# A change to a kernel

A Trainium2 kernel in raw Bass. Each change is traced through the code before it is run; then its result is given, and at the end why.

## The inputs

The reference program's inputs, by name, type and shape:

~~~text
L0_attn_x: float32 [16, 256, 128]
L0_attn_h_filter: float32 [4, 128]
L0_attn_g_filter: float32 [4, 128]
L0_attn_h_synth: float32 [4, 128]
L0_attn_g_synth: float32 [4, 128]
L0_attn_norm_gamma: float32 [128]
L0_attn_norm_beta: float32 [128]
L0_ffn_ln1_w: float32 [4, 128]
L0_ffn_ln2_w: float32 [4, 128]
L0_ffn_wq: float32 [4, 128, 1024]
L0_ffn_wk: float32 [4, 128, 256]
L0_ffn_wv: float32 [4, 128, 256]
L0_ffn_wo: float32 [4, 1024, 128]
L0_ffn_wr: float32 [4, 128, 8]
L0_ffn_wg: float32 [4, 8, 128, 256]
L0_ffn_wu: float32 [4, 8, 128, 256]
L0_ffn_wd: float32 [4, 8, 256, 128]
L0_c: float32 [16, 128]
L0_wmod: float32 [128, 768]
~~~

## The kernel

This version passes the check below. Parts that the changes do not touch are left out, as marked.

~~~python
from contextlib import ExitStack
import numpy as np
import concourse.bass as bass
from concourse import mybir
F32 = mybir.dt.float32
F32R = mybir.dt.float32r
BF16 = mybir.dt.bfloat16
U32 = mybir.dt.uint32
ALU = mybir.AluOpType
ACT = mybir.ActivationFunctionType
AX = mybir.AxisListType.X
P = 128
B, S, C = 16, 256, 128
NT = B * S // P
ST = S // P
L, NH, NKV, HD, FF, NE = 4, 16, 4, 64, 256, 8
TAPS = 4
LH = 8
EPS = 1e-5
ATTN_EPS = 1e-6
NEG = -8.0e9
# ... lines 22 to 28 stand in the diff
    ang = (pos[:, None] * inv).astype(np.float32)
    emb = np.concatenate([ang, ang], axis=-1)
    cos, sin = np.cos(emb).astype(np.float32), np.sin(emb).astype(np.float32)
    sin[:, :HD // 2] *= -1.0
# ... lines 33 to 47 stand in the diff
    def take(self, *shape):
        n = int(np.prod(shape))
        ap = self.t[:, self.at:self.at + n]
        self.at += n
        assert self.at <= self.size, self.at
        if len(shape) == 2:
            ap = ap.rearrange("p (a b) -> p a b", a=shape[0])
        if len(shape) == 3:
            ap = ap.rearrange("p (a b c) -> p a b c", a=shape[0], b=shape[1])
        return ap
def bass_program(nc, I, out):
    ctx = ExitStack()
    with ctx:
        ARENA_AT, SIZE = 20480, 52200
        arena = Arena(nc.alloc_sbuf_tensor_at("arena", [P, SIZE], F32, offset=ARENA_AT), SIZE)
        def take_f32r(name, *shape):
            n = int(np.prod(shape))
            arena.at += -arena.at % 8
            t = nc.alloc_sbuf_tensor_at(name, [P, n], F32R, offset=ARENA_AT + 4 * arena.at)
            arena.take(n)
            return Arena(t, n).take(*shape)
        sel_exp = ctx.enter_context(nc.sbuf_tensor("sel_exp", [3 * NE, NE * P], BF16))
        comb_parts = ctx.enter_context(nc.sbuf_tensor("comb_parts", [P, 4, 3 * NE], BF16))
        combT = ctx.enter_context(nc.sbuf_tensor("combT", [3 * NE, PAIR], BF16))
        ident_bf = ctx.enter_context(nc.sbuf_tensor("ident_bf", [P, P], BF16))
        psum = ctx.enter_context(nc.psum_tensor("psum", [P, 8, 512], F32))
        sems = {}
        def sem(name):
            if name not in sems:
                sems[name] = ctx.enter_context(nc.semaphore(name))
            return sems[name]
# ... lines 79 to 81 left out
        consts = arena.take(K_END)
        ident = consts[:, K_ID:K_ID + P]
# ... lines 84 to 96 stand in the diff
        done_flags = arena.take(16)
        arena.at += -arena.at % 8
# ... lines 99 to 104 left out
        arena.at = before_moe_w
# ... lines 106 to 111 left out
        rows = arena.take(5, C)
# ... lines 113 to 134 left out
        arena.at = at_q
        xc_a = arena.take(NT, C)
        arena.at = at_q
        syn = arena.take(B, S)
        arena.at = at_q
        sq2 = arena.take(NT, C)
        sq = x
        arena.at = shared
        hT = arena.take(S)
        after_hT = arena.at
        xs = arena.take(ST, C)
        z = arena.take(ST, C)
# ... lines 147 to 159 stand in the diff
        negmax = arena.take(4, 8)
        rowsum = arena.take(4, 8)
# ... lines 162 to 173 stand in the diff
        junk2 = arena.take(4, C)
        ms2 = arena.take(4)
# ... lines 176 to 191 left out
        RING = 4
# ... lines 193 to 199 left out
        arena.at = SIZE - 3 * NE * FF - 8
        assert arena.at >= max(experts_end, attention_end)
        w_hi = [take_f32r(f"w{m}_hi", NE * FF) for m in range(3)]
        arena.at = before_moe_w
# ... lines 204 to 215 left out
        def _(sp):
            def load(dst, src, name):
                sp.dma_start(dst, src).then_inc(sem(name), 16)
# ... lines 219 to 224 left out
            for q, n in enumerate(["h_filter", "g_filter", "h_synth", "g_synth"]):
                load(filt[:, q, :], I[n + "_T"], "filt_in")
            for q, n in enumerate(["L0_attn_norm_gamma", "L0_attn_norm_beta"]):
                load(gamma_beta[0:B, q, :], I[n].rearrange("(a c) -> a c", a=1).partition_broadcast(B), "rows_in")
            load(sel_seq[0:B].rearrange("p b m -> p (b m)"), I["sel_seq"], "rows_in")
            load(lnw[:, 0, :], I["ln1_T"], "small_in")
# ... lines 231 to 240 stand in the diff
                sp.dma_start(wu, I["L0_ffn_wu"][d].rearrange("l e h f -> (l h) e f")).then_inc(sem("wmoe_in"), 16)
                wdv = I["L0_ffn_wd"][d].rearrange("l e (f p) n -> (l p) e f n", p=P)
                for f in range(2):
                    sp.dma_start(wd[:, :, f, :], wdv[:, :, f, :]).then_inc(sem("wmoe_in"), 16)
                sp.dma_start(wr, I["L0_ffn_wr"][d].rearrange("l h n -> (l h) n")).then_inc(sem("wmoe_in"), 16)
# ... lines 246 to 248 left out
            with sp.Fori(0, L - 1) as l:
                phase_done(sp, 1 + 2 * l)
                attn_weights(l + 1)
                phase_done(sp, 2 + 2 * l)
                moe_weights(l + 1)
            ov = out.rearrange("b (t p) c -> p (b t) c", p=P)
            for q in range(4):
# ... lines 256 to 299 stand in the diff
        def all_pairs(eng, l, experts):
            experts(l * NP_, 0, 0, True, False)
# ... lines 302 to 306 left out
        def _(pe):
            T = nc.tensor
# ... lines 309 to 314 left out
            for b in range(B):
# ... lines 316 to 320 left out
                for t in range(ST):
                    mm = T.transpose(psum[:, b % 2, t * P:(t + 1) * P], xc_a[:, b * ST + t, :], ident)
# ... lines 323 to 343 left out
            for g in range(8):
                mm = T.transpose(psum[:, 4 + g // 4, (g % 4) * P:(g % 4 + 1) * P],
# ... lines 346 to 348 left out
            for b in range(B):
                r = slice(64 * (b % 2), 64 * (b % 2) + 64)
                bank = [6, 7][b // 8] if b % 2 == 0 else [0, 1][b // 8]
                mm = T.matmul(psum[:, bank, (b // 2 % 4) * P:(b // 2 % 4 + 1) * P], q_tok[r, b // 2, :], v_tok[r, b // 2, :],
# ... lines 353 to 358 left out
            for b in range(B):
                mm = T.matmul(psum[:, 4 + b // 8, (b % 8) * 64:(b % 8 + 1) * 64], zmat[:, b, :], qf[:, b, :],
                              start=True, stop=True)
            mm.then_inc(sem("numden_mm"), 1)
            for b in range(B):
                pe.wait_ge(sem("syn_ready"), 1)
                if b >= 4:
                    pe.wait_ge(sem("yt_copied"), b - 3)
                bank = [0, 1, 6, 7][b % 4]
# ... lines 368 to 389 stand in the diff
                    bank_is_free(i + 1)
# ... lines 391 to 403 stand in the diff
                    mm.then_inc(sem("t_full"), 1)
                weigh(q, 0, n)
                weigh(q, 2, n).then_inc(sem("o_full"), 1)
            def weigh(q, i, n):
                pe.wait_ge(sem("t_free"), 1 + n + i + 2)
                c0 = 128 * i
                def head(h, tile):
# ... lines 411 to 419 stand in the diff
                head(0, 1)
                return head(1, 1)
            def turn_h(sg, n, k, started):
                pe.wait_ge(sem("z_ready"), 1 + sg + 1)
                if started:
                    pe.wait_ge(sem("t_free"), 1 + t_waited(n, k))
# ... lines 426 to 449 stand in the diff
                for t in range(ST):
# ... lines 451 to 474 stand in the diff
                for t in range(ST):
                    for c in range(NH // 2):
# ... lines 477 to 490 stand in the diff
                if not first:
# ... lines 492 to 505 stand in the diff
                        prepare(l * NP_, q - 2, False, sg)
                        attend(4 * sg + q, q, n + T_LAST[q], T_LAST[q])
                    k = s_place(S_END, True)
                    project_out(sg, k, s_waited(sg, k))
            PREP_AT_PE = {2: 0, 4: 1, 8: 2, 10: 3, 11: 4, 12: 5, 13: 6, 14: 7, 15: 8}
            OWN_AT_PE = {0: 9, 1: 10}
            def prepare(pg, step, running=True, last_sg=None):
                if step == 0:
                    pe.wait_ge(sem("z2_ready"), 1 + pg + 1)
                    if not running:
                        pe.wait_ge(sem("s_free"), 1 + s_index(last_sg, s_place(S_HEAD[3] + 3, True)) + 1)
                    pe.wait_ge(sem("comb_bc_ready"), 1 + NE * pg - (1 if running else 0))
                    for t in range(4):
                        mm = T.transpose(psum[:, prep_bank(running, 0), t * P:(t + 1) * P], z2[:, t, :], ident)
                    mm.then_inc(sem("h2T_mm"), 1)
                if step == 1:
                    pe.wait_ge(sem("h2T_ready"), pg + 1)
                    pe.wait_ge(sem("comb_bc_ready"), 1 + NE * pg)
                    for t in range(4):
                        mm = T.matmul(psum[:, prep_bank(running, 1), t * NE:(t + 1) * NE], h2T[:, t * P:(t + 1) * P], wr,
                                      start=True, stop=True)
                    mm.then_inc(sem("logits_mm"), 1)
                if step == 2:
                    pe.wait_ge(sem("comb_ready"), pg + 1)
                    for t in range(4):
                        mm = T.transpose(psum[0:3 * NE, 6, t * 64:(t + 1) * 64].bitcast(BF16), comb_parts[:, t, :],
# ... lines 532 to 584 left out
            with pe.Fori(0, L) as l:
# ... lines 586 to 598 stand in the diff
                    prepare(l * NP_, step, False)
# ... lines 600 to 602 left out
        def _(act):
            A = nc.scalar
            act.wait_ge(sem("pool_const"), 2)
            for name in ACT_FROM_ONE:
                A.copy(done_flags[:, 0:1], done_flags[:, 5:6]).then_inc(sem(name), 1)
                act.wait_ge(sem(name), 1)
            act.wait_ge(sem("c_in"), 16)
            A.activation(scT, cT, ACT.Silu).then_inc(sem("silu_c"), 1)
# ... lines 611 to 640 left out
            def exps(qg, q):
                act.wait_ge(sem("negmax_ready"), qg + 1)
                for k in range(8):
                    i, t = k // 2, k % 2
                    a = probs[:, q, i, 0:P] if t == 0 else probs[:, q, i, P:3 * P]
                    ins = A.activation(a, a, ACT.Exp, bias=negmax[:, q, k:k + 1], accum_out=rowsum[:, q, k:k + 1])
                ins.then_inc(sem("exp_done"), 1)
            def copy_probs(q, n, k):
                for i in range(4):
                    act.wait_ge(sem("t_full"), n + i + 1)
                    A.copy(probsT[:, 4 * (q % 2) + i, :], psum[:, t_bank(k + i), 0:3 * P]).then_inc(sem("t_free"), 1)
            def copy_h(n, k):
# ... lines 653 to 672 stand in the diff
                    c = bass.ds(s * W_PIECE, W_PIECE)
                    A.copy(w_hi[m][:, c], w_all[m][:, c]).then_inc(sem("w_hi_ready"), 1)
            def sequence(l, s, first, last):
                sg = l * B + s
                n = t_index(sg, 0)
                new = T_LAST if last else T_NEW
                if not first:
                    copy_probs(2, n + T_OLD[2], T_OLD[2])
                exps(4 * sg, 0)
                if not first:
                    copy_probs(3, n + T_OLD[3], T_OLD[3])
                exps(4 * sg + 1, 1)
# ... lines 685 to 696 stand in the diff
                    prepare(l * NP_, 0, 0, False)
                    for q in (2, 3):
                        copy_probs(q, n + T_LAST[q], T_LAST[q])
                    prepare(l * NP_, 1, 0, False)
            PREP_AT_ACT = {3: 0, 5: 1, 11: 3, 12: 4, 13: 5, 14: 6, 15: 7}
            OWN_AT_ACT = {0: 8, 1: 9, 2: 10}
            def prepare(pg, step, par, running=True):
                if step == 0:
                    act.wait_ge(sem("h2T_mm"), pg + 1)
                    A.mul(h2_hi[:, par, :], psum[:, prep_bank(running, 0), :], lnw_now[:, 1:2])
                    A.mul(h2T, psum[:, prep_bank(running, 0), :], lnw_now[:, 1:2]).then_inc(sem("h2T_ready"), 1)
# ... lines 708 to 742 left out
            with act.Fori(0, L) as l:
# ... lines 744 to 755 stand in the diff
                for step in range(3, 8):
                    prepare(l * NP_, step, 0)
                all_pairs(act, l, experts)
                A.copy(done_flags[:, 0:1], done_flags[:, 5:6]).then_inc(sem("phase_end"), 1)
        @block.gpsimd
        def _(pool):
            G = nc.gpsimd
            G.dma_start(sel_exp[:, :], I["sel_exp"]).then_inc(sem("sel_exp_in"), 16)
            G.memset(minus_half, -0.5).then_inc(sem("pool_const"), 1)
            G.memset(done_flags[:, 5:8], 0.0).then_inc(sem("pool_const"), 1)
# ... lines 766 to 769 left out
            for a, n in ((hp, S), (low1, S // 2), (high1, S // 2), (low2, S // 4), (high2, S // 4)):
                G.memset(a[:, :, 0:1], 0.0)
                ins = G.memset(a[:, :, n + 1:a.shape[-1]], 0.0)
# ... lines 773 to 779 left out
            G.memset(done_flags[:, 1:2], 0.0).then_inc(sem("phase_end"), 1)
            def load_x(sg, s):
                pool.wait_ge(sem("z_ready"), 1 + sg)
                G.tensor_tensor(done_flags[:, 6:7], done_flags[:, 7:8], done_flags[:, 7:8], ALU.add)
                G.tensor_copy(xs, x[:, bass.ds(s * ST, ST), :]).then_inc(sem("xs_ready"), 1)
            def root(sg):
                pool.wait_ge(sem("ms_ready"), sg + 1)
                G.tensor_tensor(rstd, ms, minus_half[:, 0:ST], ALU.pow).then_inc(sem("rstd_ready"), 1)
            def normalise(qg, q):
                pool.wait_ge(sem("rinv_ready"), qg + 1)
                r = rinv[:, q, :].rearrange("p (i t) -> p i t", t=2)
                for t in range(2):
# ... lines 792 to 807 stand in the diff
                if not first:
                    normalise(4 * sg - 1, 3)
                if not last:
                    root(sg + 1)
                normalise(4 * sg, 0)
                if last:
                    prepare(l * NP_, 0, 0)
# ... lines 815 to 821 stand in the diff
            def prepare(pg, p, step):
                if step == 0:
                    pool.wait_ge(sem("z2_ready"), 1 + pg)
                    G.tensor_tensor(done_flags[:, 6:7], done_flags[:, 7:8], done_flags[:, 7:8], ALU.add)
                    G.tensor_copy(xs2, x[:, bass.ds(p * 4, 4), :]).then_inc(sem("xs2_ready"), 1)
                if step == 1:
                    pool.wait_ge(sem("ms2_ready"), pg + 1)
                    G.tensor_tensor(rstd2, ms2, minus_half[:, 0:4], ALU.pow).then_inc(sem("rstd2_ready"), 1)
# ... lines 830 to 840 left out
            with pool.Fori(0, L) as l:
                phase_done(pool, 2 * l)
                pool.wait_ge(sem("small_in"), 32)
                for j in range(2):
                    ins = G.tensor_copy(lnw_now[:, j:j + 1], lnw[:, j, bass.ds(l, 1)])
# ... lines 846 to 855 stand in the diff
                G.memset(done_flags[:, 1:2], 0.0).then_inc(sem("phase_end"), 1)
        @block.vector
        def _(dve):
            V = nc.vector
            class Steps:
                def __init__(self, base):
                    self.base, self.n = base, 0
                def __call__(self, ins):
                    ins.then_inc(sem("dve_step"), 1)
# ... lines 865 to 1011 left out
            def mean_square(sg):
                dve.wait_ge(sem("xs_ready"), sg + 1)
                for t in range(ST):
                    ins = V.tensor_tensor_reduce(junk[:, t, :], xs[:, t, :], xs[:, t, :], 1.0 / C, EPS, ALU.mult, ALU.add,
                                                 ms[:, t:t + 1])
                ins.then_inc(sem("ms_ready"), 1)
            def scale_rows(sg):
                dve.wait_ge(sem("rstd_ready"), sg + 1)
                for t in range(ST):
# ... lines 1021 to 1056 stand in the diff
            def copy_v(n):
                dve.wait_ge(sem("s_full"), n + 1)
                V.tensor_copy(v.rearrange("p t c -> p (t c)"), psum[:, s_bank(S_V), :]).then_inc(sem("s_free"), 1)
            def mask_and_max(sg, q, first, last):
                for i in range(4):
                    k = s_place(S_HEAD[q] + i, last)
                    n = s_index(sg, k, first)
                    dve.wait_ge(sem("s_full"), n + 1)
# ... lines 1065 to 1069 left out
                                           rowmax[:, q, 2 * i + 1:2 * i + 2]).then_inc(sem("s_free"), 1)
                dve.wait_ge(sem("s_free"), 1 + n + 1)
                V.tensor_scalar(negmax[:, q, :], rowmax[:, q, :], -1.0, None, ALU.mult) \
                    .then_inc(sem("negmax_ready"), 1)
            def invert(qg, q):
                dve.wait_ge(sem("exp_done"), qg + 1)
                V.reciprocal(rinv[:, q, :], rowsum[:, q, :]).then_inc(sem("rinv_ready"), 1)
            def copy_o(qg, q):
                dve.wait_ge(sem("o_full"), qg + 1)
                V.tensor_copy(oT[:, 2 * q:2 * q + 2, :].rearrange("p a b -> p (a b)"), psum[:, O_BANK, :]) \
                    .then_inc(sem("o_free"), 1)
            def update_x(sg, s, k, n):
                dve.wait_ge(sem("s_full"), n + 1)
                xv = x[:, bass.ds(s * ST, ST), :]
                V.tensor_tensor(xv, xv, psum[:, s_bank(k), 0:S].rearrange("p (t c) -> p t c", t=ST), ALU.add) \
# ... lines 1085 to 1095 stand in the diff
                    c = bass.ds(s * W_PIECE, W_PIECE)
                    V.tensor_tensor(w_lo[m][:, c], w_all[m][:, c], w_hi[m][:, c].bitcast(F32), ALU.subtract) \
                        .then_inc(sem("w_lo_ready"), 1)
            def sequence(l, s, first, last):
                sg = l * B + s
                mask_and_max(sg, 0, first, last)
                if not first:
                    invert(4 * sg - 1, 3)
                    copy_o(4 * sg - 2, 2)
                if not last:
                    mean_square(sg + 1)
                mask_and_max(sg, 1, first, last)
                invert(4 * sg, 0)
                if not last:
                    scale_rows(sg + 1)
                if not first:
                    copy_o(4 * sg - 1, 3)
                copy_v(s_index(sg, S_V, first))
                invert(4 * sg + 1, 1)
                if not first:
                    update_x(sg - 1, s - 1, S_OUT, s_index(sg, S_OUT))
                if not last:
                    low_h_rows(sg + 1, t_index(sg, T_H))
                else:
                    prepare(l * NP_, 0, 0)
                mask_and_max(sg, 2, first, last)
# ... lines 1122 to 1133 stand in the diff
                    invert(4 * sg + 3, 3)
                    copy_o(4 * sg + 2, 2)
                    prepare(l * NP_, 5, 0)
                    prepare(l * NP_, 2, 0, False)
                    copy_o(4 * sg + 3, 3)
                    k = s_place(S_END, True)
                    update_x(sg, s, k, s_index(sg, k))
                    prepare(l * NP_, 3, 0)
            PREP_STEPS = 15
            def prepare(pg, part, par, running=True):
                st = Steps(STEPS0 + pg * PREP_STEPS)
                if part == 0:
                    dve.wait_ge(sem("xs2_ready"), pg + 1)
                    for t in range(4):
                        ins = V.tensor_tensor_reduce(junk2[:, t, :], xs2[:, t, :], xs2[:, t, :], 1.0 / C, EPS,
# ... lines 1149 to 1151 left out
                if part == 1:
                    dve.wait_ge(sem("rstd2_ready"), pg + 1)
                    for t in range(4):
                        ins = V.tensor_scalar(z2[:, t, :], xs2[:, t, :], rstd2[:, t:t + 1], None, ALU.mult)
# ... lines 1156 to 1227 left out
            with dve.Fori(0, L) as l:
                phase_done(dve, 2 * l)
# ... lines 1230 to 1242 stand in the diff
                prepare(l * NP_, 4, 0)
                all_pairs(dve, l, experts)
# ... lines 1245 to 1247 left out
            for q in range(4):
                xq = seqs(x)[:, q * NQ:(q + 1) * NQ]
                gq = gb_rows[:, q * NQ:(q + 1) * NQ, :].rearrange("p b (a c) -> p b a c", a=1)
                V.tensor_tensor(xq, xq, gq.broadcast_to([P, NQ, ST, C]), ALU.mult).then_inc(sem("out_gated"), 1)
                dve.wait_ge(sem("out_gated"), q + 1)
                V.tensor_tensor(seqs(x1)[:, q * NQ:(q + 1) * NQ], seqs(x1)[:, q * NQ:(q + 1) * NQ], xq, ALU.add) \
                    .then_inc(sem("out_ready"), 1)
def kernel(**inputs):
    import concourse.bacc as _bacc
# ... lines 1257 to 1270 stand in the diff
        a = np.ascontiguousarray(a)
        arrays["in_" + n] = a
        aps[n] = nc.dram_tensor("in_" + n, a.shape, mybir.dt.from_np(a.dtype), kind="ExternalInput").ap()
    out = nc.dram_tensor("out_0", (B, S, C), F32, kind="ExternalOutput").ap()
# ... lines 1275 to 1277 left out
~~~

## The check

Each version is built for the chip and then run in the instruction-level simulator with its race detector on. The run must end, and the outputs must be finite and agree with the reference within bounds. A version can fail by a data race, a semaphore race, a deadlock, NaN or inf, wrong values, a read of memory that it has not written, or a refusal by the build. The simulator fills memory that was never written with NaN and refuses most reads of bytes that still belong to an earlier tile.

## Change 1, to the kernel above

~~~diff
--- before.py
+++ after.py
@@ -22,7 +22,8 @@
 SCALE = HD ** -0.5
 PAIR = 2 * S
 NP_ = B * S // PAIR
-K_ID, K_MASK, K_COS, K_SIN, K_BD, K_IOTA, K_END = 0, 128, 384, 512, 640, 768, 776
+QK_COLS = 2 * (NH + NKV) * HD
+K_ID, K_MASK, K_BD, K_IOTA, K_COS, K_SIN, K_END = 0, 128, 384, 512, 520, 776, 1032
 def shape_constants():
     pos = np.arange(S, dtype=np.float32)
     inv = (1.0 / np.float32(10000.0) ** (np.arange(0, HD, 2, dtype=np.float32) / np.float32(HD))).astype(np.float32)
@@ -33,15 +34,23 @@
     k = np.zeros((P, K_END), np.float32)
     k[:, K_ID:K_ID + P] = np.eye(P)
     k[:, K_MASK + P:K_MASK + 2 * P] = np.where(np.tril(np.ones((P, P))) > 0, 0.0, NEG)
-    for t in range(ST):
-        k[:, K_COS + t * HD:K_COS + (t + 1) * HD] = cos[t * P:(t + 1) * P]
-        k[:, K_SIN + t * HD:K_SIN + (t + 1) * HD] = sin[t * P:(t + 1) * P]
+    k[:, K_COS:K_COS + S] = np.concatenate([cos, cos], axis=1).T
+    k[:, K_SIN:K_SIN + S] = np.concatenate([sin, sin], axis=1).T
     g = np.arange(P) // LH
     k[:, K_BD:K_BD + P] = g[:, None] == g[None, :]
     k[:, K_IOTA:K_IOTA + NE] = np.arange(NE)
     sel_seq = np.repeat(np.eye(B, dtype=np.float32), P, axis=1)
     sel_exp = np.repeat(np.tile(np.eye(NE, dtype=np.float32), (3, 1)), P, axis=1)
     return k, sel_seq, sel_exp
+def head_blocks(w):
+    n = w.shape[-1] // HD
+    r = n // NKV
+    lead = w.shape[:-1]
+    order = w.reshape(*lead, NKV // 2, 2, r, HD)
+    return np.swapaxes(order, -3, -2).reshape(*lead, n * HD)
+def other_half(w):
+    lead = w.shape[:-1]
+    return w.reshape(*lead, w.shape[-1] // HD, 2, HD // 2)[..., ::-1, :].reshape(w.shape)
 class Arena:
     def __init__(self, tensor, size):
         self.t, self.size, self.at = tensor, size, 0
@@ -84,13 +93,14 @@
         mask = consts[:, K_MASK:K_MASK + 2 * P]
         blockdiag = consts[:, K_BD:K_BD + P]
         iota8 = consts[:, K_IOTA:K_IOTA + NE]
+        cosT = consts[:, K_COS:K_COS + S]
+        sinT = consts[:, K_SIN:K_SIN + S]
         lnw = arena.take(2, L)
         lnw_now = arena.take(2)
         minus_half = arena.take(NT)
         arena.at += -arena.at % 8
         at_wq = arena.at
-        wq = arena.take(NH * HD)
-        wk = arena.take(NKV * HD)
+        wqk = arena.take(QK_COLS)
         wv = arena.take(NKV * HD)
         wo = arena.take(NH // 2, C)
         wr = arena.take(NE)
@@ -147,13 +157,12 @@
         junk = arena.take(ST, C)
         ms = arena.take(ST)
         rstd = arena.take(ST)
-        qk_raw = arena.take(5, 512)
-        rope_b = arena.take(4, 512)
-        qr = arena.take(ST, NH * HD)
-        kr = arena.take(ST, NKV * 2 * HD)
+        ROPE_RING = 3
+        own_part = arena.take(ROPE_RING, 512)
+        turned_part = arena.take(ROPE_RING, 512)
+        QKT = [arena.take(2 + NH // 2, S)]
         next_qk_end = arena.at
-        QT = arena.take(NH // 2, S)
-        KT = arena.take(2, NKV, S)
+        QKT.append(arena.take(2 + NH // 2, S))
         v = arena.take(ST, NKV * HD)
         probs = arena.take(4, 4, 3 * P)
         rowmax = arena.take(4, 8)
@@ -162,12 +171,12 @@
         rinv = arena.take(4, 8)
         probsT = arena.take(8, 3 * P)
         oT = arena.take(NH // 2, S)
-        wq_hi = take_f32r("wq_hi", NH * HD)
+        wqk_hi = take_f32r("wqk_hi", QK_COLS)
         h_hi = take_f32r("h_hi", S)
         h_lo = take_f32r("h_lo", S)
         attention_end = arena.at
         arena.at = at_wq
-        wq_lo = take_f32r("wq_lo", NH * HD)
+        wqk_lo = take_f32r("wqk_lo", QK_COLS)
         arena.at = after_hT
         xs2 = arena.take(4, C)
         z2 = arena.take(4, C)
@@ -231,10 +240,9 @@
             load(lnw[:, 1, :], I["ln2_T"], "small_in")
             def attn_weights(l):
                 d = bass.ds(l, 1) if not isinstance(l, int) else slice(l, l + 1)
-                sp.dma_start(wq, I["L0_ffn_wq"][d].rearrange("l h n -> (l h) n")).then_inc(sem("wattn_in"), 16)
-                sp.dma_start(wk, I["L0_ffn_wk"][d].rearrange("l h n -> (l h) n")).then_inc(sem("wattn_in"), 16)
+                sp.dma_start(wqk, I["wqk"][d].rearrange("l h n -> (l h) n")).then_inc(sem("wattn_in"), 16)
                 sp.dma_start(wv, I["L0_ffn_wv"][d].rearrange("l h n -> (l h) n")).then_inc(sem("wattn_in"), 16)
-                sp.dma_start(wo, I["L0_ffn_wo"][d].rearrange("l (c p) n -> (l p) c n", p=P)).then_inc(sem("wattn_in"), 16)
+                sp.dma_start(wo, I["wo_blocks"][d].rearrange("l (c p) n -> (l p) c n", p=P)).then_inc(sem("wattn_in"), 16)
             def moe_weights(l):
                 d = bass.ds(l, 1) if not isinstance(l, int) else slice(l, l + 1)
                 sp.dma_start(wg, I["L0_ffn_wg"][d].rearrange("l e h f -> (l h) e f")).then_inc(sem("wmoe_in"), 16)
@@ -256,44 +264,39 @@
                 sp.wait_ge(sem("out_ready"), q + 1)
                 sp.dma_start(ov[:, q * 8:(q + 1) * 8, :], x1[:, q * 8:(q + 1) * 8, :]).then_inc(sem("out_written"), 16)
             sp.wait_ge(sem("out_written"), 64)
-        N_ATTN_W, N_MOE_W = 4 * 16, 5 * 16
+        N_ATTN_W, N_MOE_W = 3 * 16, 5 * 16
         S_BANK, T_BANK, O_BANK = 0, 4, 7
-        S_PER, T_PER = NH + 7, NH + 7
-        S_HEAD = {0: 0, 1: 4, 2: 10, 3: 19}
-        S_V, S_OUT, S_QK, S_END = 8, 9, 14, 23
-        T_OLD, T_H, T_NEW, T_QK = {2: 0, 3: 4}, 8, {0: 9, 1: 19}, 13
-        T_FIRST = T_PER - 6
+        N_QK = 10
+        S_PER, T_PER = NH + 2 + N_QK, NH + 1
+        S_HEAD = {0: 0, 1: 4, 2: 10, 3: 14 + N_QK}
+        S_V, S_OUT, S_QK, S_END = 8, 9, 14, 18 + N_QK
+        T_OLD, T_H, T_NEW = {2: 0, 3: 4}, 8, {0: 9, 1: 13}
         T_LAST = {0: 8, 1: 12, 2: 16, 3: 20}
-        S_FIRST = S_END - 5
         def s_place(k, last):
-            return k - 5 if last and k >= S_QK else k
+            return k - N_QK if last and k >= S_QK else k
         def s_bank(k):
             return S_BANK + k % 4
         def s_index(sg, k, first=False):
-            return sg * S_PER + (5 if first and k < S_OUT else 4) + k
-        def s_waited(sg, k, first=False, last=False):
-            lag = 3 if k < 3 or (first and k > S_OUT) else 4
+            return sg * S_PER + (N_QK if first and k < S_OUT else N_QK - 1) + k
+        def s_waited(sg, k, first=False):
+            lag = 3 if first and k > S_OUT else 4
             return s_index(sg, k, first) - lag + 1
         def t_index(sg, k):
-            return sg * T_PER - 1 + k
+            return sg * T_PER - (T_H - 1) + k
         def t_waited(n, k):
             return n - (1 if k < 2 else 2)
-        def t_turned(sg, first):
-            return sg * T_PER + 7 if first else t_index(sg, 0) - 4
         def t_bank(k):
             return T_BANK + k % 3
         def half(h):
             return slice(h * NT // 2, (h + 1) * NT // 2)
         def prep_bank(running, k):
             return (5 if running else 0) + k
-        def as_heads(a):
-            return a.rearrange("p (t j e) -> p t j e", t=ST, j=NKV)
-        def k_copy(d):
-            return kr.rearrange("p t (j d e) -> p t j d e", j=NKV, d=2)[:, :, :, d, :]
+        def kv_head(q, half):
+            return 2 * (q // 2) + half
         def middle_sequences(eng, sequence):
             with eng.Fori(0, (B - 2) // 2) as i:
                 for j in (1, 2):
-                    sequence(2 * i + j)
+                    sequence(2 * i + j, j % 2)
         NU = 2 * NE
         DOWN_LAG = 4
         ROUND_LAG = 2
@@ -368,22 +371,17 @@
                 for t in range(ST):
                     mm = T.transpose(psum[:, bank, t * P:(t + 1) * P], syn[:, b, t * P:(t + 1) * P], ident)
                 mm.then_inc(sem("yt_mm"), 1)
-            def scores(sg, q, first, last):
-                if q == 0:
-                    pe.wait_ge(sem("t_free"), 1 + t_turned(sg, first))
-                    pe.wait_ge(sem("k_odd_copied"), 2 * (sg + 1))
+            def scores(sg, par, q, first, last):
+                pe.wait_ge(sem("rope_done"), 1 + 5 * sg + 2 + q)
                 def place(i):
                     return s_place(S_HEAD[q] + i, last)
                 def bank_is_free(i):
-                    if q == 3 and not last:
-                        pe.wait_ge(sem("qk_copied"), 5 * (sg + 1) + 2 + i)
-                    else:
-                        pe.wait_ge(sem("s_free"), 1 + s_waited(sg, place(i), first))
+                    pe.wait_ge(sem("s_free"), 1 + s_waited(sg, place(i), first))
                 def product(i, rows, keys):
                     r = slice(64 * (i % 2), 64 * (i % 2) + 64)
                     out = psum[:, s_bank(place(i)), 0:P] if rows == 0 else psum[:, s_bank(place(i)), P:3 * P]
-                    return T.matmul(out, QT[r, (4 * q + i) // 2, rows * P:(rows + 1) * P], KT[r, i % 2, q, 0:keys],
-                                    start=True, stop=True)
+                    return T.matmul(out, QKT[par][r, 2 + 2 * q + i // 2, rows * P:(rows + 1) * P],
+                                    QKT[par][r, q // 2, 0:keys], start=True, stop=True)
                 for i in (0, 2):
                     bank_is_free(i)
                     product(i, 0, P)
@@ -391,13 +389,11 @@
                     product(i + 1, 0, P)
                     product(i, 1, 2 * P).then_inc(sem("s_full"), 1)
                     product(i + 1, 1, 2 * P).then_inc(sem("s_full"), 1)
-            def attend(qg, q, n, k, after_k=None):
+            def attend(qg, q, n, k):
                 pe.wait_ge(sem("probs_ready"), qg + 1)
                 pe.wait_ge(sem("o_free"), 1 + qg)
                 for i in range(4):
                     pe.wait_ge(sem("t_free"), 1 + t_waited(n + i, k + i))
-                    if after_k is not None and i in (1, 2):
-                        pe.wait_ge(sem("k_odd_copied"), 2 * after_k + i)
                     for j in range(3):
                         mm = T.transpose(psum[:, t_bank(k + i), j * P:(j + 1) * P],
                                          probs[:, q, i, j * P:(j + 1) * P], ident)
@@ -411,9 +407,9 @@
                     r = slice(64 * h, 64 * h + 64)
                     pt = probsT[:, 4 * (q % 2) + i + h, :]
                     if tile == 0:
-                        return T.matmul(psum[r, O_BANK, c0:c0 + S], v[:, 0, q * HD:(q + 1) * HD], pt[:, 0:S],
+                        return T.matmul(psum[r, O_BANK, c0:c0 + S], v[:, 0, kv_head(q, h) * HD:(kv_head(q, h) + 1) * HD], pt[:, 0:S],
                                         start=True, stop=False, skip_group_check=True)
-                    return T.matmul(psum[r, O_BANK, c0 + P:c0 + S], v[:, 1, q * HD:(q + 1) * HD], pt[:, S:S + P],
+                    return T.matmul(psum[r, O_BANK, c0 + P:c0 + S], v[:, 1, kv_head(q, h) * HD:(kv_head(q, h) + 1) * HD], pt[:, S:S + P],
                                     start=False, stop=True, skip_group_check=True)
                 head(0, 0)
                 head(1, 0)
@@ -426,24 +422,18 @@
                 for t in range(ST):
                     mm = T.transpose(psum[:, t_bank(k), t * P:(t + 1) * P], z[:, t, :], ident)
                 mm.then_inc(sem("t_full"), 1)
-            def project_qk(sg, h_n, n, k0, first):
+            def project_qk(sg, h_n, now=None, now_first=False):
                 pe.wait_ge(sem("t_free"), 1 + h_n + 1)
                 pe.wait_ge(sem("h_lo_ready"), sg + 1)
-                for u in range(5):
-                    if u == 4:
-                        pe.wait_ge(sem("qk_copied"), 5 * sg + 1)
-                    elif not first:
-                        pe.wait_ge(sem("s_free"), 1 + n + u - 3)
-                    bank = s_bank(k0 + u)
-                    if u < 4:
-                        rows, cols = slice(u // 2 * P, (u // 2 + 1) * P), slice(u % 2 * 512, (u % 2 + 1) * 512)
-                        T.matmul(psum[:, bank, :], h_hi[:, rows], wq_hi[:, cols], start=True, stop=False)
-                        T.matmul(psum[:, bank, :], h_hi[:, rows], wq_lo[:, cols], start=False, stop=False)
-                        mm = T.matmul(psum[:, bank, :], h_lo[:, rows], wq_hi[:, cols], start=False, stop=True)
-                    else:
-                        for t in range(ST):
-                            mm = T.matmul(psum[:, bank, t * 256:(t + 1) * 256], hT[:, t * P:(t + 1) * P], wk,
-                                          start=True, stop=True)
+                for m in range(N_QK):
+                    if now is not None:
+                        pe.wait_ge(sem("s_free"), 1 + s_waited(now, S_QK + m, now_first))
+                    for i in range(2):
+                        out = psum[:, s_bank(S_QK + m), i * S:(i + 1) * S]
+                        cols = slice((2 * m + i) * P, (2 * m + i + 1) * P)
+                        T.matmul(out, wqk_hi[:, cols], h_hi, start=True, stop=False)
+                        T.matmul(out, wqk_lo[:, cols], h_hi, start=False, stop=False)
+                        mm = T.matmul(out, wqk_hi[:, cols], h_lo, start=False, stop=True)
                     mm.then_inc(sem("s_full"), 1)
             def project_v(sg, first):
                 pe.wait_ge(sem("s_free"), 1 + s_waited(sg, S_V, first))
@@ -451,24 +441,6 @@
                     mm = T.matmul(psum[:, s_bank(S_V), t * 256:(t + 1) * 256], hT[:, t * P:(t + 1) * P], wv,
                                   start=True, stop=True)
                 mm.then_inc(sem("s_full"), 1)
-            def turn_qk(sg, n, k0, first=False):
-                for u in range(6):
-                    if u == 0:
-                        pe.wait_ge(sem("rope_done"), 1 + 5 * sg + 4)
-                    if u == 4:
-                        pe.wait_ge(sem("rope_done"), 1 + 5 * sg + 5)
-                        pe.wait_ge(sem("k_copy_ready"), sg + 1)
-                    if u >= 2 or not first:
-                        pe.wait_ge(sem("t_free"), 1 + n + u - 2)
-                    for i in range(2):
-                        for t in range(ST):
-                            if u < 4:
-                                src = qr[:, t, (2 * u + i) * P:(2 * u + i + 1) * P]
-                            else:
-                                src = kr[:, t, (2 * (u - 4) + i) * P:(2 * (u - 4) + i + 1) * P]
-                            mm = T.transpose(psum[:, t_bank(k0 + u), (2 * i + t) * P:(2 * i + t + 1) * P],
-                                             src, ident)
-                    mm.then_inc(sem("t_full"), 1)
             def project_out(sg, k, waited):
                 pe.wait_ge(sem("o_free"), 1 + 4 * sg + 4)
                 pe.wait_ge(sem("s_free"), 1 + waited)
@@ -477,14 +449,14 @@
                         mm = T.matmul(psum[:, s_bank(k), t * P:(t + 1) * P], oT[:, c, t * P:(t + 1) * P], wo[:, c, :],
                                       start=(c == 0), stop=(c == NH // 2 - 1))
                 mm.then_inc(sem("s_full"), 1)
-            def sequence(l, s, first, last):
+            def sequence(l, s, par, first, last):
                 sg = l * B + s
                 n = t_index(sg, 0)
                 new = T_LAST if last else T_NEW
-                scores(sg, 0, first, last)
+                scores(sg, par, 0, first, last)
                 if not first:
                     attend(4 * sg - 2, 2, n + T_OLD[2], T_OLD[2])
-                scores(sg, 1, first, last)
+                scores(sg, par, 1, first, last)
                 if not first:
                     attend(4 * sg - 1, 3, n + T_OLD[3], T_OLD[3])
                 project_v(sg, first)
@@ -492,14 +464,12 @@
                     project_out(sg - 1, S_OUT, s_waited(sg, S_OUT))
                 if not last:
                     turn_h(sg + 1, n + T_H, T_H, True)
-                scores(sg, 2, first, last)
+                scores(sg, par, 2, first, last)
                 if not last:
-                    project_qk(sg + 1, n + T_H, s_index(sg, S_QK), S_QK, False)
+                    project_qk(sg + 1, n + T_H, sg, first)
                 attend(4 * sg, 0, n + new[0], new[0])
-                scores(sg, 3, first, last)
-                if not last:
-                    turn_qk(sg + 1, n + T_QK, T_QK)
-                attend(4 * sg + 1, 1, n + new[1], new[1], None if last else sg + 1)
+                scores(sg, par, 3, first, last)
+                attend(4 * sg + 1, 1, n + new[1], new[1])
                 if last:
                     pe.wait_ge(sem("wmoe_in"), N_MOE_W * (l + 1))
                     for q in (2, 3):
@@ -586,13 +556,12 @@
                 phase_done(pe, 2 * l)
                 pe.wait_ge(sem("wattn_in"), N_ATTN_W * (l + 1))
                 s0 = l * B
-                turn_h(s0, s0 * T_PER, T_FIRST - 1, False)
-                pe.wait_ge(sem("wq_lo_ready"), l + 1)
-                project_qk(s0, s0 * T_PER, s0 * S_PER, S_FIRST, True)
-                turn_qk(s0, s0 * T_PER + 1, T_FIRST, True)
-                sequence(l, 0, True, False)
-                middle_sequences(pe, lambda s: sequence(l, s, False, False))
-                sequence(l, B - 1, False, True)
+                turn_h(s0, s0 * T_PER, T_H - 1, False)
+                pe.wait_ge(sem("wqk_lo_ready"), l + 1)
+                project_qk(s0, s0 * T_PER)
+                sequence(l, 0, 0, True, False)
+                middle_sequences(pe, lambda s, par: sequence(l, s, par, False, False))
+                sequence(l, B - 1, 1, False, True)
                 phase_done(pe, 1 + 2 * l)
                 pe.wait_ge(sem("wmoe_in"), N_MOE_W * (l + 1))
                 for step in range(2, 9):
@@ -653,20 +622,6 @@
                 act.wait_ge(sem("t_full"), n + 1)
                 A.mul(h_hi, psum[:, t_bank(k), 0:S], lnw_now[:, 0:1])
                 A.mul(hT, psum[:, t_bank(k), 0:S], lnw_now[:, 0:1]).then_inc(sem("t_free"), 1)
-            def copy_raw(n, k):
-                for u in range(5):
-                    act.wait_ge(sem("s_full"), n + u + 1)
-                    A.copy(qk_raw[:, u, :], psum[:, s_bank(k + u), :]).then_inc(sem("qk_copied"), 1)
-            def copy_qk(n, k):
-                for u in range(6):
-                    act.wait_ge(sem("t_full"), n + u + 1)
-                    src = psum[:, t_bank(k + u), :]
-                    if u < 4:
-                        ins = A.copy(QT[:, 2 * u:2 * u + 2, :].rearrange("p a b -> p (a b)"), src)
-                    else:
-                        ins = A.copy(KT[0:64, 0, 2 * (u - 4):2 * (u - 4) + 2, :].rearrange("p a b -> p (a b)"),
-                                     src[0:64])
-                    ins.then_inc(sem("t_free"), 1)
             def round_weights(l, s):
                 act.wait_ge(sem("wmoe_in"), N_MOE_W * (l + 1))
                 for m in range(3):
@@ -685,12 +640,8 @@
                 if not last:
                     copy_h(n + T_H, T_H)
                 round_weights(l, s)
-                if not last:
-                    copy_raw(s_index(sg, S_QK), S_QK)
                 copy_probs(0, n + new[0], new[0])
                 exps(4 * sg + 2, 2)
-                if not last:
-                    copy_qk(n + T_QK, T_QK)
                 copy_probs(1, n + new[1], new[1])
                 exps(4 * sg + 3, 3)
                 if last:
@@ -744,12 +695,10 @@
                 phase_done(act, 2 * l)
                 s0 = l * B
                 act.wait_ge(sem("wattn_in"), N_ATTN_W * (l + 1))
-                A.copy(wq_hi, wq).then_inc(sem("wq_hi_ready"), 1)
-                copy_h(s0 * T_PER, T_FIRST - 1)
-                copy_raw(s0 * S_PER, S_FIRST)
-                copy_qk(s0 * T_PER + 1, T_FIRST)
+                A.copy(wqk_hi, wqk).then_inc(sem("wqk_hi_ready"), 1)
+                copy_h(s0 * T_PER, T_H - 1)
                 sequence(l, 0, True, False)
-                middle_sequences(act, lambda s: sequence(l, s, False, False))
+                middle_sequences(act, lambda s, par: sequence(l, s, False, False))
                 sequence(l, B - 1, False, True)
                 A.copy(done_flags[:, 0:1], done_flags[:, 5:6]).then_inc(sem("phase_end"), 1)
                 phase_done(act, 1 + 2 * l)
@@ -792,16 +741,13 @@
                     a = probs[:, q, :, 0:P] if t == 0 else probs[:, q, :, P:3 * P]
                     ins = G.tensor_tensor(a, a, r[:, :, t:t + 1].broadcast_to([P, 4, P * (t + 1)]), ALU.mult)
                 ins.then_inc(sem("probs_ready"), 1)
-            def rope_adds(sg, n):
+            def rope_adds(sg, n, par):
                 for u in range(5):
-                    pool.wait_ge(sem("s_free"), 1 + n + u + 1)
-                    a, b = qk_raw[:, u, :], rope_b[:, u % 4, :]
-                    if u < 4:
-                        G.tensor_tensor(qr[:, u // 2, (u % 2) * 512:(u % 2 + 1) * 512], a, b, ALU.add) \
-                            .then_inc(sem("rope_done"), 1)
-                    else:
-                        G.tensor_tensor(k_copy(0), as_heads(a), as_heads(b), ALU.add).then_inc(sem("rope_done"), 1)
-            def sequence(l, s, first, last):
+                    pool.wait_ge(sem("s_free"), 1 + n + 2 * u + 2)
+                    G.tensor_tensor(QKT[par][:, 2 * u:2 * u + 2, :].rearrange("p a b -> p (a b)"),
+                                    own_part[:, u % ROPE_RING, :], turned_part[:, u % ROPE_RING, :], ALU.add) \
+                        .then_inc(sem("rope_done"), 1)
+            def sequence(l, s, par, first, last):
                 sg = l * B + s
                 if not last:
                     load_x(sg + 1, s + 1)
@@ -815,7 +761,7 @@
                     prepare(l * NP_, 0, 1)
                 normalise(4 * sg + 1, 1)
                 if not last:
-                    rope_adds(sg + 1, s_index(sg, S_QK))
+                    rope_adds(sg + 1, s_index(sg, S_QK, first), 1 - par)
                 normalise(4 * sg + 2, 2)
                 if last:
                     normalise(4 * sg + 3, 3)
@@ -846,10 +792,10 @@
                 s0 = l * B
                 load_x(s0, 0)
                 root(s0)
-                rope_adds(s0, s0 * S_PER)
-                sequence(l, 0, True, False)
-                middle_sequences(pool, lambda s: sequence(l, s, False, False))
-                sequence(l, B - 1, False, True)
+                rope_adds(s0, s0 * S_PER, 0)
+                sequence(l, 0, 0, True, False)
+                middle_sequences(pool, lambda s, par: sequence(l, s, par, False, False))
+                sequence(l, B - 1, 1, False, True)
                 G.memset(done_flags[:, 1:2], 0.0).then_inc(sem("phase_end"), 1)
                 phase_done(pool, 1 + 2 * l)
                 all_pairs(pool, l, experts)
@@ -1021,36 +967,16 @@
                     ins = V.tensor_scalar(z[:, t, :], xs[:, t, :], rstd[:, t:t + 1], None, ALU.mult)
                 ins.then_inc(sem("z_ready"), 1)
             def rope(sg, n):
-                def turned_half(u):
-                    parts = [(slice(0, 512), u // 2, 8)] if u < 4 else [(slice(0, 256), 0, 4), (slice(256, 512), 1, 4)]
-                    hf = HD // 2
-                    for sl, t, nh in parts:
-                        src = qk_raw[:, u, sl].rearrange("p (h d) -> p h d", h=nh)
-                        dst = rope_b[:, u % 4, sl].rearrange("p (h d) -> p h d", h=nh)
-                        sin = consts[:, K_SIN + t * HD:K_SIN + (t + 1) * HD].rearrange("p (a d) -> p a d", a=1)
-                        V.tensor_tensor(dst[:, :, 0:hf], src[:, :, hf:HD], sin[:, :, 0:hf].broadcast_to([P, nh, hf]),
-                                        ALU.mult)
-                        ins = V.tensor_tensor(dst[:, :, hf:HD], src[:, :, 0:hf],
-                                              sin[:, :, hf:HD].broadcast_to([P, nh, hf]), ALU.mult)
-                    ins.then_inc(sem("rope_turned"), 1)
-                def own_part(u):
-                    dve.wait_ge(sem("rope_turned"), 5 * sg + u + 1)
-                    parts = [(slice(0, 512), u // 2, 8)] if u < 4 else [(slice(0, 256), 0, 4), (slice(256, 512), 1, 4)]
-                    for sl, t, nh in parts:
-                        src = qk_raw[:, u, sl].rearrange("p (h d) -> p h d", h=nh)
-                        cos = consts[:, K_COS + t * HD:K_COS + (t + 1) * HD].rearrange("p (a d) -> p a d", a=1)
-                        ins = V.tensor_tensor(src, src, cos.broadcast_to([P, nh, HD]), ALU.mult)
-                    ins.then_inc(sem("s_free"), 1)
+                def by_table(dst, m, table):
+                    dve.wait_ge(sem("s_full"), n + m + 1)
+                    V.tensor_tensor(dst.rearrange("p (i s) -> p i s", i=2),
+                                    psum[:, s_bank(S_QK + m), :].rearrange("p (i s) -> p i s", i=2),
+                                    table.rearrange("p (i s) -> p i s", i=1).broadcast_to([P, 2, S]),
+                                    ALU.mult).then_inc(sem("s_free"), 1)
                 for u in range(5):
-                    dve.wait_ge(sem("qk_copied"), 5 * sg + u + 1)
-                    dve.wait_ge(sem("rope_done"), 1 + 5 * sg + max(u - 3, 0))
-                    turned_half(u)
-                    if u >= 1:
-                        own_part(u - 1)
-                own_part(4)
-                dve.wait_ge(sem("s_free"), 1 + n + 5)
-                V.tensor_tensor(k_copy(1), as_heads(qk_raw[:, 4, :]), as_heads(rope_b[:, 0, :]), ALU.add) \
-                    .then_inc(sem("k_copy_ready"), 1)
+                    dve.wait_ge(sem("rope_done"), 1 + 5 * sg + max(u - ROPE_RING + 1, 0))
+                    by_table(own_part[:, u % ROPE_RING, :], 2 * u, cosT)
+                    by_table(turned_part[:, u % ROPE_RING, :], 2 * u + 1, sinT)
             def low_h_rows(sg, n):
                 dve.wait_ge(sem("t_free"), 1 + n + 1)
                 V.tensor_tensor(h_lo, hT, h_hi.bitcast(F32), ALU.subtract).then_inc(sem("h_lo_ready"), 1)
@@ -1085,11 +1011,6 @@
                     .then_inc(sem("s_free"), 1)
                 dve.wait_ge(sem("s_free"), 1 + n + 1)
                 V.tensor_scalar(xv, xv, 100.0, -100.0, ALU.min, ALU.max)
-            def copy_k_odd(sg, n, k):
-                for u in (4, 5):
-                    dve.wait_ge(sem("t_full"), n + u + 1)
-                    V.tensor_copy(KT[64:P, 1, 2 * (u - 4):2 * (u - 4) + 2, :].rearrange("p a b -> p (a b)"),
-                                  psum[64:P, t_bank(k + u), :]).then_inc(sem("k_odd_copied"), 1)
             def low_weights(sg, s):
                 for m in range(3):
                     dve.wait_ge(sem("w_hi_ready"), 3 * sg + m + 1)
@@ -1122,12 +1043,10 @@
                 if last:
                     prepare(l * NP_, 1, 0)
                 if not last:
-                    rope(sg + 1, s_index(sg, S_QK))
+                    rope(sg + 1, s_index(sg, S_QK, first))
                 copy_o(4 * sg, 0)
                 mask_and_max(sg, 3, first, last)
                 invert(4 * sg + 2, 2)
-                if not last:
-                    copy_k_odd(sg + 1, t_index(sg, T_QK), T_QK)
                 low_weights(sg, s)
                 copy_o(4 * sg + 1, 1)
                 if last:
@@ -1230,13 +1149,12 @@
                 s0 = l * B
                 mean_square(s0)
                 scale_rows(s0)
-                dve.wait_ge(sem("wq_hi_ready"), l + 1)
-                V.tensor_tensor(wq_lo, wq, wq_hi.bitcast(F32), ALU.subtract).then_inc(sem("wq_lo_ready"), 1)
+                dve.wait_ge(sem("wqk_hi_ready"), l + 1)
+                V.tensor_tensor(wqk_lo, wqk, wqk_hi.bitcast(F32), ALU.subtract).then_inc(sem("wqk_lo_ready"), 1)
                 low_h_rows(s0, s0 * T_PER)
                 rope(s0, s0 * S_PER)
-                copy_k_odd(s0, s0 * T_PER + 1, T_FIRST)
                 sequence(l, 0, True, False)
-                middle_sequences(dve, lambda s: sequence(l, s, False, False))
+                middle_sequences(dve, lambda s, par: sequence(l, s, False, False))
                 sequence(l, B - 1, False, True)
                 V.memset(done_flags[:, 2:3], 0.0).then_inc(sem("phase_end"), 1)
                 phase_done(dve, 1 + 2 * l)
@@ -1257,14 +1175,19 @@
     from concourse.bass_utils import run_bass_kernel_spmd as _run
     nc = _bacc.Bacc("TRN2", target_bir_lowering=False, num_devices=1)
     k, sel_seq, sel_exp = shape_constants()
-    given = {n: inputs[n] for n in ("L0_attn_x", "L0_wmod", "L0_attn_norm_gamma", "L0_attn_norm_beta", "L0_ffn_wq",
-                                    "L0_ffn_wk", "L0_ffn_wv", "L0_ffn_wo", "L0_ffn_wr", "L0_ffn_wg", "L0_ffn_wu",
+    given = {n: inputs[n] for n in ("L0_attn_x", "L0_wmod", "L0_attn_norm_gamma", "L0_attn_norm_beta",
+                                    "L0_ffn_wv", "L0_ffn_wr", "L0_ffn_wg", "L0_ffn_wu",
                                     "L0_ffn_wd")}
     given["cT"] = np.asarray(inputs["L0_c"]).T
     for n in ("h_filter", "g_filter", "h_synth", "g_synth"):
         given[n + "_T"] = np.asarray(inputs["L0_attn_" + n]).T
     given["ln1_T"] = np.asarray(inputs["L0_ffn_ln1_w"]).T
     given["ln2_T"] = np.asarray(inputs["L0_ffn_ln2_w"]).T
+    wq, wk = (head_blocks(np.asarray(inputs[n])) for n in ("L0_ffn_wq", "L0_ffn_wk"))
+    wo = np.asarray(inputs["L0_ffn_wo"])
+    given["wo_blocks"] = np.swapaxes(head_blocks(np.swapaxes(wo, 1, 2)), 1, 2)
+    units = [w[..., i * 2 * P:(i + 1) * 2 * P] for w in (wk, wq) for i in range(w.shape[-1] // (2 * P))]
+    given["wqk"] = np.concatenate([half for w in units for half in (w, other_half(w))], axis=-1)
     given.update(consts=k, sel_seq=sel_seq, sel_exp=sel_exp)
     arrays, aps = {}, {}
     for n, a in given.items():
~~~

### Trace

1. Hunks in order.
- Constants: K_COS/K_SIN become transposed 256-column tables and K_END grows from 776 to 1032. `head_blocks` and `other_half` are host reorderings.
- Arena: `wqk` (2560 columns) replaces wq and wk. qk_raw, rope_b, qr, kr, QT and KT give way to `own_part`, `turned_part` (3 slots each) and two `QKT`. `wqk_hi` and `wqk_lo` widen.
- SP: 3 attention loads, N_ATTN_W = 48.
- Indices: S_PER = 28, T_PER = 17, N_QK = 10, new lags, `kv_head`, a parity argument.
- PE: scores, weigh and project_qk are rewritten; turn_qk is removed.
- ACT: copy_raw and copy_qk are removed, with semaphore qk_copied.
- Pool: rope_adds writes QKT.
- DVE: rope reads PSUM and increments s_free; copy_k_odd is removed.
- Host: wo_blocks and wqk are built.

2. Is the weight layout consistent? wk has 256 columns, one unit; wq has 1024, four units. Each unit is followed by its half-swapped form, so 5 × 512 = 2560 = QK_COLS. Group m uses columns 256m to 256m+255, so even m is own and odd m is turned. `other_half` swaps the 32-wide halves, and `sin[:, :HD // 2] *= -1.0` supplies the sign, so own·cos + turned·sin is the rotation. Unit 0 fills QKT blocks 0 and 1 (K); units 1 to 4 fill blocks 2 to 9 (Q).

3. Do heads pair correctly? `head_blocks` on wq orders as (pair, r, kv in pair). Query block 2q + i//2 belongs to pair q//2, and the key block used is `q // 2`, with rows 64·(i%2) on both sides. V uses 2·(q//2) + half, which matches. oT block 2q + i//2 meets wo_blocks, ordered by the same function along its contraction axis. The values agree.

4. Do the S counts agree? Sequence 0 of a layer has 10 prologue groups (indices 0 to 9), 16 scores, V and 10 QK, so 37 items. For sg = 1, `s_index(1, 0)` = 28 + 9 + 0 = 37. With first set, k = 0 gives 10, V gives 18, and k = 10 gives 19 after the skipped S_OUT. The last sequence's S_END becomes place 18, index 420 + 9 + 18 = 447, and the next layer starts at 16·28 = 448. The numbering holds.

5. Are the banks protected inside sequences? k = 0 of sg = 0 is index 10 on bank 0; the previous user is prologue m = 6, place 20, index 6, lag 4. For first and k = 10, index 19, bank 2 was used by k = 6, index 16, lag 3, which `lag = 3 if first and k > S_OUT else 4` covers. In a middle sequence S_PER = 28 is a multiple of 4, so lag 4 is exact. For QK groups with `now` given, m = 4 waits until the earlier item on its bank is freed. These close.

6. Is the prologue protected too? The call is `project_qk(s0, s0 * T_PER)`, so `now` stays at its default None. In the body:
`if now is not None:`
`    pe.wait_ge(sem("s_free"), 1 + s_waited(now, S_QK + m, now_first))`
The only PE waits are then `t_free` ≥ 1 + h_n + 1 and `h_lo_ready` ≥ sg + 1, both before the loop. Banks are `s_bank(S_QK + m)`:
- m = 0 to 3: banks 2, 3, 0, 1
- m = 4 to 7: banks 2, 3, 0, 1
- m = 8, 9: banks 2, 3
So m = 4 rewrites bank 2, all 512 columns, right after m = 3. The old code had five groups here, and for u = 4, the only reuse, it waited on qk_copied ≥ 5·sg + 1. That wait went with the removal, and no other replaces it.

7. Could something else order DVE's read of m = 0 before PE's write of m = 4? DVE reads bank 2 in `by_table(own_part[:, 0, :], 0, cosT)` after `s_full` ≥ n + 1, which PE raises when m = 0 ends. That is producer to consumer only. The return signal is `s_free`, incremented by that `tensor_tensor`, and PE does not look at it in this loop. h_lo_ready precedes `rope(s0, s0 * S_PER)` in DVE order, so it says nothing of rope's reads. The Trainium skill's PSUM page says that a TensorE write and a VectorE access to one bank and quadrant at once raise a collision rather than stall. Ordering is therefore the kernel's task, and none is present for m = 4 to 9.

8. Is it real in time as well as in principle? Each group is six 256-column matmuls, while each DVE read is 512 fp32 elements from PSUM at one element per cycle, roughly 0.65 µs or more. PE's pace depends on its f32r cost, which the Trainium skill does not state. The unordered pair exists at any pace. If PE runs ahead, m = 4 also replaces m = 0's data, giving wrong K.

9. Does rope_done order the small rings? Slot u%3 is reused after unit u−3, and DVE waits 1 + 5·sg + max(u−2, 0), so u = 3 waits for one add. Pool's add u waits `s_free` ≥ 1 + n + 2u + 2, covering both products. scores q waits 1 + 5·sg + 2 + q; q = 0 needs units 0 and 1, q = 3 needs all five. Sound.

10. Is the double buffer safe? Sequence 0 uses par 0, `j % 2` gives 1 then 0, and the last uses 1, which equals 15 mod 2. Pool writes QKT[1 − par] for sg + 1 only after s_free from groups that PE issued after the scores of sg − 1. The old reads precede it.

11. Does T numbering survive? T_PER = 17. The prologue turn is index 0 at place 7, bank 1; T_H in sequence 0 is index 17·0 − 7 + 8 = 1. For sg = 1, k = 0 is index 10 = 1 + 1 + 8. Across the period 17 mod 3 = 2, so k = 0 meets place 15 two items back; `n - 1` with the leading 1 covers that.

12. Deadlock? In a middle sequence PE's project_qk needs DVE's rope, which follows mask_and_max 2 and needs Pool's rope_adds after normalise(4·sg+1). That needs invert(4·sg+1), earlier in DVE order, and exps 1, earlier on ACT. No cycle appears.

13. Space and legality: the attention region drops from 12800 to 10752 columns, while weights and constants add 1536, so growth is negative. Left-out uses of next_qk_end cannot be checked. `by_table` has one PSUM input, Pool reads only SBUF, and wqk_lo overlays wqk exactly as its in-place subtraction needs.

14. Weighing: the numbering, layout and rings hold. The prologue reuses PSUM banks 2, 3, 0, 1, 2, 3 with no wait on the reader, in the first layer's first project_qk. Wrong values would be a consequence, but the unordered write against read is present on every schedule and is met first. A data race report is forecast.

Verdict before the run: it fails with a data race (chance of passing: 3 in 100).

### Result

The version failed with a data race.

~~~text
PsumBankConflict: PSUM bank conflict (core 0): PE WRITE(psum) and the earlier DVE READ(psum) both use PSUM bank 2, partitions 0-31, and nothing orders them: the earlier instruction is DVE instruction #146 and engine PE is only synchronized with DVE instructions through #145.
Prior Instruction I-5469 : DVE TensorTensor wait:S[s_full]>=R[DVE_tmp_5466] out=[dt.float32@arena_49_set+22356:[[52200, 128], [1, 512]]] in=[dt.float32@psum_set+1024:[[4096, 128], [1, 512]], dt.float32@arena_49_set+10760:[[52200, 128], [0, 2], [1, 256]]] op=AluOpType.mult  update:S[s_free]++1
Current Instruction I-463 :  PE Matmult out=[dt.float32@psum_set+1024:[[4096, 128], [1, 256]]] in=[dt.float32r@h_hi_51_set:[[256, 128], [1, 256]], dt.float32r@wqk_hi_50_set+1024:[[2560, 128], [1, 128]]] start_tensor_calc=True stop_tensor_calc=False tile_size=(128, 128) tile_position=(0, 0) 
~~~

## Trying a fix

Steps 6 and 7 found this. I-463 takes `wqk_hi` from column 1024, so it is m = 4, i = 0; psum+1024 is bank 2, read for m = 0 by DVE's I-5469. The prologue branch must wait for the item four back on `s_free`.

~~~diff
--- before.py
+++ after.py
@@ -429,4 +429,6 @@
                     if now is not None:
                         pe.wait_ge(sem("s_free"), 1 + s_waited(now, S_QK + m, now_first))
+                    elif m >= 4:
+                        pe.wait_ge(sem("s_free"), 1 + sg * S_PER + m - 3)
                     for i in range(2):
                         out = psum[:, s_bank(S_QK + m), i * S:(i + 1) * S]
~~~

Prologue item m has index `sg * S_PER + m`, so the new count means item m - 4 is freed: m = 4 waits for one product. DVE's `rope` and Pool's `rope_adds` need only earlier groups, so no cycle arises. Frees per layer come to 448 = 16·28, which keeps later layers in step. The remaining risk is a second fault in the parity buffers or in left-out overlays of the arena. Chance of passing: 82 in 100.

The patched version passed the check.

The run bears out the cause and the forecast (the patched version was not run on a chip). The patch cures the fault without excess order: each count is exactly the release of the group four back, and groups 0 to 3 still start without a wait on `s_free`. The change is kept whole. The other call of `project_qk` passes `now` and already waits, so no further place needs mending. The feared second fault did not appear. That `s_free` starts at 1, and that the MoE phase does not raise it, rests on left-out lines; the printed waits inside the sequences use the same base.

## Why change 1 failed

A PSUM bank may be rewritten only when the write is ordered after the last read of it, here by the reader's `s_free`; the producer's `s_full` gives no such order. The rule is the code's own: inside the sequences every score, V, output and QK group on these four banks waits on `s_free`. Before the change, five groups ran here, and `qk_copied` guarded the single reuse, u = 4. On a chip the overlap could raise a collision error and return wrong data (not run).

The trace in hindsight. The forecast was right, and steps 6 and 7 decided it. The call that step 14 names opens every layer, so each has the gap.

A number in step 11 is false: it puts the prologue turn on bank 1, but `t_bank(7)` is 4 + 7 % 3 = 5; 1 is only its place among the three T banks, and the conclusion of the step stands.

Step 8 left PE's pace open; the report names an unordered pair, so pace did not matter to the check. Step 13 left `next_qk_end` open on left-out lines. The patched version adds only this wait and passes, so the points of steps 4, 5 and 9 to 13 brought no failure in the simulator.

To carry over. When a change raises the number of matmul groups that rotate through a fixed set of PSUM banks, or deletes a wait on the old reader, check in every call of the shared helper, including one whose default argument skips the wait, that each group that returns to a bank is ordered after the last read of it.
